# A change to a kernel

A Trainium2 kernel in Tile. Each change is traced through the code before it is run; then its result is given, and at the end why.

## The inputs

From the reference program:

~~~python
kernel_name = 'mk_macaron_d2_jaxref_r8_4ce686'
~~~

The reference program's inputs, by name, type and shape:

~~~text
L0_attn_x: float32 [16, 512, 128]
L0_attn_Wq_down: float32 [128, 1024]
L0_attn_Wk_down: float32 [128, 1024]
L0_attn_Wv_down: float32 [128, 1024]
L0_attn_Wq_up_c: float32 [64, 4]
L0_attn_Wq_up_e: float32 [64, 4]
L0_attn_Wk_up_c: float32 [64, 4]
L0_attn_Wk_up_e: float32 [64, 4]
L0_attn_Wv_up: float32 [64, 8]
L0_attn_Wc: float32 [128, 128]
L0_ffn_gamma_light: float32 [128]
L0_ffn_wq_light: float32 [128, 512]
L0_ffn_wkv_light: float32 [128, 1024]
L0_ffn_wo_light: float32 [512, 128]
L0_ffn_q_routing_token: float32 [128]
L0_ffn_kv_routing_token: float32 [128]
L0_ffn_gamma_heavy: float32 [128]
L0_ffn_wq_heavy: float32 [128, 512]
L0_ffn_wkv_heavy: float32 [1024, 128]
L0_ffn_wo_heavy: float32 [512, 128]
L1_attn_in_proj_weight: float32 [384, 128]
L1_attn_in_proj_bias: float32 [384]
L1_attn_logit_scale: float32 [16, 1, 1]
L1_attn_head_scale: float32 [16, 1, 1]
L1_attn_out_w: float32 [128, 128]
L1_attn_out_b: float32 [128]
L1_ffn_router_weight: float32 [64, 128]
L1_ffn_expert_bias: float32 [64]
L1_ffn_w1: float32 [64, 128, 64]
L1_ffn_w2: float32 [64, 64, 128]
L1_ffn_sw1: float32 [256, 128]
L1_ffn_sw2: float32 [128, 256]
~~~

## The kernel

This version passes the check below. Parts that the changes do not touch are left out, as marked.

~~~python
import math
from contextlib import ExitStack, contextmanager
import concourse.bass as bass
import concourse.tile as tile
from concourse.ap import dram_disjoint_views
from concourse import mybir
from concourse.masks import make_identity
from concourse._compat import with_exitstack
F32 = mybir.dt.float32
FR = mybir.dt.float32r
BF = mybir.dt.bfloat16
I32 = mybir.dt.int32
# ... lines 13 to 16 left out
AX = mybir.AxisListType
PSUM = bass.MemoryType.PSUM
DRAM = bass.MemoryType.DRAM
ET = mybir.EngineType
RT = 0.98
TL = 2
SHM = 0.8
ORD = (ET.Activation, ET.PE)
P = 128
NB = 16
T = 512
NW = T // P
D = 128
EPS = 1e-5
def spread(lists, shares=None):
    shares = shares or [1.0] * len(lists)
    todo = sorted(((k + 0.5) / len(l) * shares[i], i, k) for i, l in enumerate(lists) for k in range(len(l)))
    for _, i, k in todo:
        lists[i][k]()
class Kern:
    def __init__(self, tc, ctx, A, out, stop=6):
# ... lines 38 to 41 left out
        self.dram = ctx.enter_context(tc.tile_pool(name="dram", bufs=1, space=DRAM))
# ... lines 43 to 45 left out
    def ordered(self, *engines):
        traced = self.nc.cur_bb.bb.instructions
        last = traced[-1]
        yield
        traced = self.nc.cur_bb.bb.instructions
        start = next(k for k in reversed(range(len(traced))) if traced[k] is last) + 1
# ... lines 52 to 61 left out
    def psum(self, tag, bufs, shape=(P, 512), dt=F32):
        self.n += 1
        return self.ps.tile(list(shape), dt, tag=tag, name=f"{tag}_{self.n}", bufs=bufs)
    def t(self, pool, shape, dt, tag, bufs=None):
        self.n += 1
        return pool.tile(list(shape), dt, tag=tag, name=f"{tag}_{self.n}", bufs=bufs)
# ... lines 68 to 75 left out
    def setup(self):
        nc, tc, A = self.nc, self.tc, self.A
        c = self.const
        self.ident = c.tile([P, P], F32, name="ident")
        make_identity(nc, self.ident)
        nc.scalar.preload_act_table_set("natural_log_exp_and_others")
        self.x = []
        for b in range(NB):
# ... lines 84 to 86 left out
            self.x.append(xb)
    def stats(self, bs, rms, ws=range(NW)):
        nc = self.nc
        tiles = [(b, w) for b in bs for w in ws]
        n = len(tiles)
        st = self.t(self.sm, [P, n, 6], F32, f"st{n}", 2)
        mv = self.t(self.sm, [P, n, 2], F32, f"mv{n}")
        for i, (b, w) in enumerate(tiles):
# ... lines 95 to 97 left out
        v = self.t(self.sm, [P, k, n], F32, f"v{k}{n}")
        y = self.t(self.sm, [P, k, n], F32, f"y{k}{n}")
        z = self.t(self.sm, [P, k, n], F32, f"z{k}{n}")
        nc.vector.tensor_scalar(v[:, 0, :], mv[:, :, 1], EPS, None, op0=ALU.add)
        if rms:
            u = self.t(self.sm, [P, n], F32, f"u{n}")
            nc.vector.reciprocal(u, v[:, 0, :])
            nc.vector.tensor_mul(u, u, mv[:, :, 1])
            nc.vector.tensor_scalar(v[:, 1, :], u, 1e-24 / D, 2.0 ** 40, op0=ALU.max, op1=ALU.mult)
# ... lines 107 to 110 left out
        nc.vector.tensor_scalar(z, z, -0.5, 1.5, op0=ALU.mult, op1=ALU.add)
        nc.vector.tensor_mul(y, y, z)
        mean, rstd = mv[:, :, 0], y[:, 0, :]
        if not rms:
            return mean, rstd, None
        cs = self.t(self.sm, [P, n], F32, f"cs{n}")
        nc.vector.scalar_tensor_tensor(cs, rstd, 2.0 ** 20, y[:, 1, :], op0=ALU.mult, op1=ALU.mult)
        su = self.t(self.sm, [P, n], F32, f"su{n}")
        nc.vector.scalar_tensor_tensor(su, v[:, 1, :], 2.0 ** -20, y[:, 1, :], op0=ALU.mult, op1=ALU.mult)
        return mean, cs, su
    def ffn_weights(self):
        nc, tc, A, c = self.nc, self.tc, self.A, self.const
        self.W = {}
        with tc.tile_pool(name="wprep", bufs=2, reuse_waits="tile") as wp:
            for kind in ("light", "heavy"):
# ... lines 126 to 137 left out
                for g in range(2):
                    pq = self.psum("s", 2, (64, 512))
# ... lines 140 to 151 left out
                else:
# ... lines 153 to 156 left out
                    for g in range(2):
                        pv = self.psum("s", 2)
# ... lines 159 to 167 left out
                for g in range(2):
                    pm = self.psum("s", 2)
# ... lines 170 to 208 left out
    def ffn_front(self, st, b):
        nc = self.nc
        L = {}
        def norm():
            mean, cs, su = self.stats([b], True)
            L["xh"] = xh = self.t(self.pool, [P, NW, D], F32, "pr", 4)
            for w in range(NW):
                nc.vector.tensor_scalar(xh[:, w, :], self.x[b][:, w, :], mean[:, w:w + 1], cs[:, w:w + 1], op0=ALU.subtract, op1=ALU.mult)
            nc.sync.dma_start(st["xd"][b * T:(b + 1) * T, :].rearrange("(w p) d -> p w d", p=P), xh)
            for r in range(2):
                nc.vector.tensor_copy(st["su"][:, r, b * NW:(b + 1) * NW], su)
        def turn():
            pt = self.psum("tr", 2)
            for w in range(NW):
                nc.tensor.transpose(pt[:, w * P:(w + 1) * P], L["xh"][:, w, :], self.ident)
            L["xT"] = self.t(self.pool, [P, T], F32, "pT", 3)
            nc.scalar.copy(L["xT"], pt)
# ... lines 226 to 233 left out
    def route(self, st):
# ... lines 235 to 237 left out
        bank = self.psum("sm", 1)
        steps = []
        def begin():
            nc.tensor.transpose(bank[:, 0:P], st["su"].rearrange("p r t -> p (r t)"), self.ident)
            R["s"] = self.t(p, [P, P], F32, "rt_s", 1)
            nc.vector.tensor_mul(R["s"], st["s"], bank[:, 0:P])
            R["mx"] = self.t(p, [P, 1], F32, "rt_mx", 1)
            nc.vector.tensor_reduce(R["mx"], R["s"], axis=AX.X, op=ALU.max)
        def begin2():
            pm = bank[0:1, P:2 * P]
# ... lines 248 to 277 left out
        def keys():
            key = self.t(p, [P, P], F32, "rt_key", 1)
# ... lines 280 to 315 left out
        steps = [begin, begin2, begin3]
# ... lines 317 to 321 left out
    def soft(self, U, nh, nk, tag):
# ... lines 323 to 326 left out
        sm = self.t(self.sm, [P, nh], F32, f"{tag}sm")
# ... lines 328 to 337 left out
    def turn(self, pr):
        nc = self.nc
        pt = self.psum("tr", 2)
        for i in range(4):
            nc.tensor.transpose(pt[:, i * P:(i + 1) * P], pr[:, i * P:(i + 1) * P], self.ident)
        pT = self.t(self.pool, [P, 512], F32, "pT", 3)
        nc.vector.tensor_copy(pT, pt)
        return pT
    def pf(self):
        return self.psum("pj", 2, (P, D))
    def light(self, st, b):
        nc = self.nc
        W = self.W["light"]
        L = {}
        def begin():
            xh = self.t(self.pool, [P, NW, D], F32, "xhat2", 2)
            nc.sync.dma_start(xh, st["xd"][b * T:(b + 1) * T, :].rearrange("(w p) d -> p w d", p=P))
            pt = self.psum("tr", 2)
            for w in range(NW):
                nc.tensor.transpose(pt[:, w * P:(w + 1) * P], xh[:, w, :], self.ident)
            L["xT"] = (self.t(self.pool, [P, T], FR, "xTh", 2), self.t(self.pool, [P, T], FR, "xTl", 2))
            self.split(L["xT"][0], L["xT"][1], pt)
            L["v"] = {}
        def proj_v(w):
            tw = slice(w * P, (w + 1) * P)
            pv = self.psum("pj", 2)
# ... lines 364 to 366 left out
        def proj_t(g, h):
            if h == 0:
                L["t", g] = (self.t(self.pool, [P, 4, T], FR, "th", 2), self.t(self.pool, [P, 4, T], FR, "tl", 2))
            pj = self.psum("pj", 2)
# ... lines 371 to 377 left out
        def unit(g, w):
# ... lines 379 to 385 left out
            def turn():
                U["pT"] = self.turn(U["p"])
            def av():
# ... lines 389 to 398 left out
                    nc.vector.tensor_copy(L["at"][:, w - 1:w + 1, 2 * g:2 * g + 2, :], po)
            def out():
                if g == 0 or w % 2 == 0:
                    return
                for w1 in (w - 1, w):
                    pf = self.pf()
                    for c in range(4):
                        nc.tensor.matmul(pf, L["at"][:, w1, c, :], W["wo"][:, c, :], start=(c == 0), stop=(c == 3))
# ... lines 407 to 409 left out
    def heavy(self, st, b):
        nc = self.nc
        W = self.W["heavy"]
        L = {}
        def begin():
            loc, gix, sel = st["routed"]
            xg = self.t(self.pool, [P, 3, D], F32, "xg", 3)
            for i, col in enumerate((gix[:, 0, b:b + 1], gix[:, 0, 16 + b:17 + b], gix[:, 1, 16 + b:17 + b])):
                nc.gpsimd.indirect_dma_start(xg[:, i, :], None, st["xd"], bass.IndirectOffsetOnAxis(col, axis=0))
            L["xg"] = xg
            L["oh"] = self.t(self.pool, [P, T], F32, "xhat2", 2)
            nc.vector.tensor_scalar(L["oh"], self.iota, loc[:, b:b + 1], None, op0=ALU.is_equal)
# ... lines 422 to 431 left out
        def proj_v(j):
            pv = self.psum("pj", 2)
# ... lines 434 to 436 left out
        def proj_t(g):
            pj = self.psum("pj", 2)
# ... lines 439 to 449 left out
        def unit(g):
# ... lines 451 to 455 left out
            def turn():
                U["pT"] = self.turn(U["p"])
            def av():
                if g == 0:
                    L["po"] = self.psum("o", 1)
                for j in range(2):
                    for e in range(2):
                        h = 2 * g + e
                        nc.tensor.matmul(L["po"][64 * e:64 * e + 64, g * P:(g + 1) * P], L["v"][j][:, h * 64:(h + 1) * 64],
                                         U["pT"][:, (2 * e + j) * P:(2 * e + j + 1) * P], start=(j == 0), stop=(j == 1))
                if g == 3:
                    L["at"] = self.t(self.pool, [P, 512], F32, "at", 1)
                    nc.vector.tensor_copy(L["at"], L["po"])
            def out():
# ... lines 470 to 472 left out
                pf = self.pf()
                for c in range(4):
                    nc.tensor.matmul(pf, L["at"][:, c * P:(c + 1) * P], W["wo"][:, c, :], start=(c == 0), stop=(c == 3))
# ... lines 476 to 478 left out
            def add():
# ... lines 480 to 488 left out
    def pipeline(self, parts):
# ... lines 490 to 493 left out
        steps = []
# ... lines 495 to 499 left out
    def ffn(self, tag, gated=False):
        nc, tc = self.nc, self.tc
        with tc.tile_pool(name=f"ffn{tag}", bufs=1, reuse_waits="tile") as self.pool, tc.tile_pool(name=f"ffns{tag}", bufs=3, reuse_waits="tile") as self.sm, self.banks(f"ffn{tag}"):
# ... lines 503 to 564 left out
    def attn(self):
# ... lines 566 to 568 left out
        with tc.tile_pool(name="attn", bufs=1, reuse_waits="tile") as p, tc.tile_pool(name="attns", bufs=3, reuse_waits="tile") as self.sm, self.banks("attn"):
# ... lines 570 to 586 left out
            S = {}
            def front(b):
                L = {}
                def norm():
                    mean, rstd, _ = self.stats([b], False)
                    L["xn"] = self.t(p, [P, NW, D], F32, "xn", 1)
                    for w in range(NW):
                        nc.vector.tensor_scalar(L["xn"][:, w, :], self.x[b][:, w, :], mean[:, w:w + 1], rstd[:, w:w + 1], op0=ALU.subtract, op1=ALU.mult)
                def turn():
                    pt = self.psum("pj", 2)
                    for w in range(NW):
                        nc.tensor.transpose(pt[:, w * P:(w + 1) * P], L["xn"][:, w, :], self.ident)
                    L["x"] = (self.t(p, [P, T], FR, "axh", 1), self.t(p, [P, T], FR, "axl", 1))
                    self.split(L["x"][0], L["x"][1], pt)
                    L["f"] = self.t(p, [P, 2, T], F32, "qk", 1)
                def project(i, m):
                    pa = self.psum("pj", 2)
                    self.mm3(pa, self.AW["qk"[i], m], L["x"])
                    f = L["f"][:, i, :]
                    if m == 0:
                        nc.vector.tensor_mul(f, pa, self.rope[:, 0, :])
                    else:
                        r = self.t(p, [P, T], F32, "rot", 1)
                        nc.vector.tensor_mul(r, pa, self.rope[:, 1, :])
                        nc.gpsimd.tensor_add(f, f, r)
                def project_v():
                    pv = self.psum("pj", 2)
                    for w in range(NW):
                        tw = slice(w * P, (w + 1) * P)
                        self.mm3(pv[:, tw], (L["x"][0][:, tw], L["x"][1][:, tw]), self.AW["v", 0])
                    L["vs"] = self.t(p, [P, NW, NH, 8], F32, "vs", 4)
                    nc.scalar.copy(L["vs"], pv.rearrange("p (w h d) -> p w h d", w=NW, d=8))
# ... lines 619 to 634 left out
            def load(b, hf):
# ... lines 636 to 638 left out
                pq, pk = (S[b]["pd"][i].rearrange("i (d h) t -> (i d) h t", d=8)[:, hs, :].rearrange("r h t -> r (h t)") for i in range(2))
# ... lines 640 to 646 left out
                nc.gpsimd.tensor_copy(va[hf][:, :, :, 0:8], S[b]["vs"][:, :, HH * hf:HH * hf + HH, :])
            def maxima(b, hf):
# ... lines 649 to 651 left out
                steps = []
# ... lines 653 to 665 left out
                def last():
                    pm = self.psum("pj", 2, (32, P))
# ... lines 668 to 675 left out
            def values(b, hf):
# ... lines 677 to 690 left out
                def av(hg, j):
                    if j == 0:
                        o["po", hg] = self.psum("o", 1)
                    for e in range(4):
                        mm(o["po", hg][32 * e:32 * e + 32, j * P:T], V[:, j, 4 * hg + e, :], o[hg, j, e], start=(j == 0), stop=(j == NW - 1))
                def norm(hg):
                    o["yT", hg] = self.t(p, [P, T], F32, "yT", 2)
                    nc.scalar.copy(o["yT", hg], o["po", hg])
                def norm2(hg):
                    pq = self.psum("pj", 2)
                    for i in range(NW):
                        nc.tensor.transpose(pq[:, i * P:(i + 1) * P], o["yT", hg][:, i * P:(i + 1) * P], self.ident)
                    rc = self.t(p, [P, 16], F32, "rc", 2)
                    nc.vector.reciprocal(rc, pq.rearrange("p (g d) -> p g d", d=32)[:, :, 8])
# ... lines 705 to 707 left out
                    nc.vector.tensor_mul(S[b]["Y"][:, :, g0:g0 + 32].rearrange("p i (h d) -> p i h d", d=8),
                                         pq.rearrange("p (i h d) -> p i h d", i=NW, d=32)[:, :, :, 0:8],
                                         rc.rearrange("p (i h) -> p i h", i=NW).unsqueeze(3).to_broadcast([P, NW, 4, 8]))
                steps, late = [], []
                for hg in range(2):
                    for j in range(NW):
                        per = 4 // (NW - j) if j >= 2 else 1
                        steps += [lambda e0=e0, hg=hg, j=j, per=per: exps(hg, j, e0, per) for e0 in range(0, 4, per)]
                        late.append([lambda hg=hg, j=j: av(hg, j)] + ([lambda hg=hg: norm(hg)] if j == NW - 1 else []))
                        if len(late) > LAG:
                            steps += late.pop(0)
                return steps, sum(late, []) + [lambda: norm2(0)], [lambda: norm2(1)]
            def back(b):
                L = S[b]
                def turn():
                    pt = self.psum("pj", 2)
                    for i in range(NW):
                        nc.tensor.transpose(pt[:, i * P:(i + 1) * P], L["Y"][:, i, :], self.ident)
                    L["YT"] = self.t(p, [P, T], F32, "YT", 1)
                    nc.vector.tensor_copy(L["YT"], pt)
                def out():
                    pf = self.psum("pj", 2)
                    for i in range(NW):
                        mm(pf[:, i * P:(i + 1) * P], L["YT"][:, i * P:(i + 1) * P], self.wc, start=True, stop=True)
                    xv = self.x[b].rearrange("p w d -> p (w d)")
                    nc.vector.tensor_add(xv, xv, pf)
                return [turn, out]
            units = [(b, hf) for b in range(NB) for hf in range(2)]
            nu = len(units)
            with self.ordered(*ORD):
                for f in front(0):
                    f()
                for hf in range(2):
                    load(0, hf)
                load_v(0, 0)
                ms, last = maxima(0, 0)
                spread([ms + [last], front(1)])
                load(1, 0)
                ms, last = maxima(0, 1)
                spread([ms + [last], front(2)])
                tail, fr = [], []
                for k, (b, hf) in enumerate(units):
                    vs, l1, l2 = values(b, hf)
                    if k + 3 < nu:
                        load(*units[k + 3])
                    if k + 1 < nu:
                        tail.append(lambda: load_v(*units[k + 1]))
                    if hf == 0:
                        fr = front(b + 3) if b + 3 < NB else []
                    lists, shares = [vs, fr[5 * hf:5 * hf + 5], tail], [1.0, 1.0, 0.6]
                    if k + 2 < nu:
                        ms, last = maxima(*units[k + 2])
                        lists += [ms, [last]]
                        shares += [0.8, 1.8]
                    spread(lists, shares)
                    tail = l1 + l2 + (back(b) if hf == 1 else [])
                for f in tail:
                    f()
    def attn1_weights(self, p):
# ... lines 767 to 775 left out
        self.bo = p.tile([P, D], F32, name="bo")
        nc.sync.dma_start(self.bo, A["L1_attn_out_b"].rearrange("(o e) -> o e", o=1).to_broadcast([P, D]))
# ... lines 778 to 784 stand in the diff
        for k in range(2):
            nc.vector.tensor_copy(self.wiT[:, k * D:(k + 1) * D].rearrange("p (d h) -> p h d", d=8), pt[:, k, :].rearrange("p (h d) -> p h d", d=8))
            nc.vector.tensor_copy(self.bqk[:, k * D:(k + 1) * D].rearrange("p (d h) -> p h d", d=8), self.bi[:, k * D:(k + 1) * D].rearrange("p (h d) -> p h d", d=8))
        nc.vector.tensor_copy(self.wiT[:, 2 * D:], pt[:, 2, :])
        nc.vector.tensor_scalar(self.woT, pt[:, 3, :], hs, None, op0=ALU.mult)
# ... lines 790 to 794 left out
        nc.vector.tensor_scalar(self.qkf[:, 0, :], ls, 2.0 ** 20, None, op0=ALU.mult)
        nc.vector.memset(self.qkf[:, 1, :], 2.0 ** 20)
        self.identb1 = p.tile([P, P], BF, name="identb1")
        nc.vector.tensor_copy(self.identb1, self.ident)
    def attn1(self, gated=False):
        nc, tc = self.nc, self.tc
        mm = nc.tensor.matmul
        NS, CH, H = 3, 256, 16
        NC = NB * T // CH
        LEAD = 8
        with tc.tile_pool(name="attn1", bufs=1, reuse_waits="tile") as p, tc.tile_pool(name="attn1s", bufs=2, reuse_waits="tile") as self.sm, self.banks("attn1"):
            qh = [p.tile([P, H, 2, 2, 64], BF, name=f"qh{i}") for i in range(2)]
            kh = [p.tile([P, H, 2, 64], BF, name=f"kh{i}") for i in range(2)]
            kb = [p.tile([P, H, 2, 2, 64], BF, name=f"kb{i}") for i in range(NS)]
            qp = [p.tile([P, H, 2, 64], BF, name=f"qp{i}") for i in range(NS)]
            vb = [p.tile([P, 2, H, 32], F32, name=f"vb{i}") for i in range(NS)]
            tb = [p.tile([P, 4, 2, 2, 2, 64], BF, name=f"tb{i}") for i in range(2)]
            self.attn1_weights(p)
            cod = self.t(p, [P, 3, 2, 64], F32, "sq", 3)
# ... lines 814 to 830 left out
                nc.gpsimd.memset(vb[i][64:128, :, :, 24:25], 1.0)
            for i in range(2):
# ... lines 833 to 849 stand in the diff
            def front(c):
                L = {}
                steps = []
# ... lines 853 to 859 stand in the diff
                        f3 = L["f"].rearrange("p t k d h -> p (t k) d h")
                        L["sq"] = self.t(p, [P, 4, 8, H], F32, "sq", 3)
                        nc.gpsimd.tensor_mul(L["sq"], f3, f3)
                def norms():
                    f3 = L["f"].rearrange("p t k d h -> p (t k) d h")
                    sq = L["sq"]
                    v = self.t(p, [P, 64], F32, "nv", 2)
                    y = self.t(p, [P, 64], F32, "ny", 2)
                    z = self.t(p, [P, 64], F32, "nz", 2)
                    nc.vector.tensor_reduce(v.rearrange("p (t h) -> p t h", t=4), sq.rearrange("p t d h -> p t h d"), axis=AX.X, op=ALU.add)
                    nc.vector.tensor_scalar(v, v, 1e-24, 2.0 ** 40, op0=ALU.max, op1=ALU.mult)
                    nc.scalar.activation(y, v, AF.Ln)
                    nc.scalar.activation(y, y, AF.Exp, scale=-0.5)
                    nc.vector.tensor_mul(z, y, y)
                    nc.vector.tensor_mul(z, z, v)
                    nc.vector.tensor_scalar(z, z, -0.5, 1.5, op0=ALU.mult, op1=ALU.add)
                    nc.vector.tensor_mul(y, y, z)
                    nc.vector.tensor_mul(y.rearrange("p (t e) -> p t e", t=2), y.rearrange("p (t e) -> p t e", t=2), self.qkf.rearrange("p k h -> p (k h)").unsqueeze(1).to_broadcast([P, 2, 32]))
                    nc.gpsimd.tensor_mul(f3, f3, y.rearrange("p (t h) -> p t h", t=4).unsqueeze(2).to_broadcast([P, 4, 8, H]))
                def parts(i):
                    f4 = L["f"].rearrange("p t k d h -> p t k (d h)")
                    L["p", i] = self.t(p, [P, 2, 2, P], BF, f"part1{i}", (3, 2)[i])
                    nc.scalar.copy(L["p", i], f4)
                    if i == 0:
                        nc.gpsimd.tensor_sub(f4, f4, L["p", 0])
                    else:
                        L["p", 2] = self.t(p, [P, 2, 2, P], BF, "part12", 2)
                        nc.gpsimd.tensor_sub(L["p", 2], f4, L["p", 1])
                def turn(i):
# ... lines 889 to 895 stand in the diff
                    blk = {0: 2, 1: 1, 2: 3}[i]
                    if i == 0:
# ... lines 898 to 903 left out
                def store():
                    pp = self.t(self.dram, [4, 2, 8, H, 2 * 64], BF, "pp", 6)
                    pb = self.t(self.dram, [4, 2, 8, H, 2 * 2 * 64], BF, "pb", 6)
                    nc.sync.dma_start(pp.rearrange("i g d h e -> (d h) (i g) e"), L["tp"].rearrange("p i g t e -> p (i g) (t e)"))
                    nc.sync.dma_start(pb.rearrange("i g d h e -> (d h) (i g) e"), tb[c % 2].rearrange("p i g t a e -> p (i g) (t a e)"))
                    S[c] = (pp, pb)
                return [[lambda: project(0), lambda: project(1)], [norms], [lambda: parts(0)], [lambda: parts(1)],
                        [lambda: turn(0), lambda: turn(1), lambda: turn(2), store]]
            def load_max(c):
                u, r = c // 2 % 2, slice(64 * (c % 2), 64 * (c % 2) + 16)
                pp, pb = S[c]
                nc.sync.dma_start(qh[u][r].rearrange("p h t g e -> p (h t g e)"), pb[0].rearrange("g d h e -> (g d) (h e)"))
                nc.sync.dma_start(kh[u][r].rearrange("p h t e -> p (h t e)"), pp[3].rearrange("g d h e -> (g d) (h e)"))
            def load(c):
# ... lines 918 to 921 left out
                pq = pp.rearrange("i g d h e -> (i g d) (h e)")
                pk = pb.rearrange("i g d h e -> (i g d) (h e)")
                nc.sync.dma_start(q[0:64], pq[16:48].unsqueeze(0).to_broadcast([2, 32, H * 128]))
                nc.sync.dma_start(q[64:96], pq[0:32])
                nc.sync.dma_start(k[0:32], pk[32:48].unsqueeze(0).to_broadcast([2, 16, H * 256]))
                nc.sync.dma_start(k[32:64], pk[16:32].unsqueeze(0).to_broadcast([2, 16, H * 256]))
# ... lines 928 to 934 stand in the diff
                    r = slice(64 * g, 64 * g + 64)
                    nc.vector.tensor_add(vb[u][r, :, :, 16 * g:16 * g + 8], pv[r].rearrange("p t (h d) -> p t h d", d=8),
                                         self.bi[r, 256:384].rearrange("p (h d) -> p h d", d=8).unsqueeze(1).to_broadcast([64, 2, H, 8]))
            def maxima(c):
                u, v, r = c % NS, c // 2 % 2, slice(64 * (c % 2), 64 * (c % 2) + 36)
                mx = self.t(p, [P, H, 2], F32, "mx1", 2)
                steps = []
                def step(h):
# ... lines 943 to 945 left out
                            mm(ps[:, e, t, :], qh[v][r, h + e, t].rearrange("p g e -> p (g e)"), kh[v][r, h + e, t, :], start=True, stop=True)
                    nc.vector.tensor_reduce(mx[:, h:h + 4, :], ps, axis=AX.X, op=ALU.max, negate=True)
# ... lines 948 to 954 stand in the diff
                    for g in range(2):
                        nc.sync.dma_start(qp[u][100 + g:101 + g].rearrange("o h t e -> o (h t) e"), mh[:, 64 * g:64 * g + 64])
                steps.append(last)
                return steps
            def values(c):
                w, s = divmod(c, 8)
                u = c % NS
                o = {}
                steps = []
# ... lines 964 to 970 left out
                def av(q):
                    if q == 0:
                        o["po"] = self.psum("o", 1, (P, 4, 2, 64))
                    for t in range(2):
                        for e in range(4):
                            mm(o["po"][32 * e:32 * e + 32, q, t, :], vb[u][:, t, 4 * q + e, :], o[4 * q][:, e, t, :], start=True, stop=True)
                    if q == 3:
# ... lines 978 to 984 stand in the diff
                    rc = self.t(p, [P, H, 2], F32, "rc1", 2)
                    nc.vector.reciprocal(rc, p4[:, :, :, 8])
# ... lines 987 to 993 stand in the diff
                        YQ[w] = self.t(p, [P, NB, P], F32, "YQ", 1)
                    dst = YQ[w][:, :, 16 * s:16 * s + 16].rearrange("p b (t g n) -> p g t n b", t=2, g=2)
                    src = pt.rearrange("p g (t n b) -> p g t n b", t=2, b=NB)
                    for g in range(2):
                        nc.vector.tensor_copy(dst[:, g], src[:, g])
                for q in range(4):
                    steps.append(lambda q=q: exps(4 * q))
                    if q:
                        steps.append(lambda q=q: av(q - 1))
                steps.append(lambda: av(3))
                return steps, [norm, turn]
# ... lines 1005 to 1011 stand in the diff
                        xv = self.x[b0 + i][:, w, :]
                        nc.vector.tensor_add(xv, xv, pf[:, i, :])
                return [lambda b0=b0: step(b0) for b0 in range(0, NB, 4)]
# ... lines 1015 to 1021 stand in the diff
                for k in range(5):
                    i = c + LEAD - k
                    if 0 <= i < NC:
                        if k == 0:
                            F[i] = front(i)
                        lists.append(F[i][k])
# ... lines 1028 to 1035 stand in the diff
                        load_max(c + 3)
                    if 0 <= c + 2 < NC:
                        load(c + 2)
                        lists.append([lambda: project_v(c + 2)] + maxima(c + 2))
                    nx = []
                    if c >= 0:
# ... lines 1042 to 1047 stand in the diff
                    spread(lists)
                    tail = nx
                    if gated and c >= 0 and c % 8 == 0 and c:
# ... lines 1051 to 1058 stand in the diff
        nc, A = self.nc, self.A
        E = 64
        self.rwT = c.tile([P, E], F32, name="rwT")
        self.sw1T = c.tile([P, 2, P], F32, name="sw1T")
        self.sw2T = c.tile([P, 2, D], F32, name="sw2T")
        self.ebias = c.tile([P, E], F32, name="ebias")
        self.grp = c.tile([P, 16], F32, name="grp")
        self.gbase = c.tile([E, 1024], I16, name="gbase")
        self.io8 = c.tile([E, 8], F32, name="io8")
# ... lines 1068 to 1071 left out
        self.g = dict(keys=[c.tile([E, 1024], F32, name="keys")], sel=[c.tile([P, NW, 66], F32, name=f"sel{i}") for i in range(2)])
        with self.tc.tile_pool(name="mprep", bufs=1, reuse_waits="tile") as wp:
            rw = wp.tile([E, D], F32, name="rw")
# ... lines 1075 to 1079 left out
            nc.sync.dma_start(self.ebias, A["L1_ffn_expert_bias"].rearrange("(o e) -> o e", o=1).to_broadcast([P, E]))
            pt = self.psum("pj", 2, (P, 4, P))
            nc.tensor.transpose(pt[:, 0, 0:E], rw, self.ident[:E, :E])
            for k in range(2):
                nc.tensor.transpose(pt[:, 1 + k, :], s1[:, k, :], self.ident)
            nc.vector.tensor_copy(self.rwT, pt[:, 0, 0:E])
            nc.vector.tensor_copy(self.sw1T, pt[:, 1:3, :])
            pt = self.psum("pj", 2, (P, 2, P))
            for k in range(2):
                nc.tensor.transpose(pt[:, k, :], s2[:, k * P:(k + 1) * P], self.ident)
# ... lines 1090 to 1094 left out
            nc.vector.tensor_reduce(self.grp, g3, axis=AX.X, op=ALU.add)
            gi = wp.tile([E, 1024], I32, name="gi")
# ... lines 1097 to 1101 left out
            ji = wp.tile([E, 8], I32, name="ji")
# ... lines 1103 to 1113 left out
            for m in range(2):
                rt = self.dram.tile([NB * T + 1, 256], F32, name=f"rows{m}")
                nc.sync.dma_start(rt[NB * T:NB * T + 1, :], er)
                self.rows.append(rt)
                self.xTd.append(self.dram.tile([NB, P, T], F32, name=f"xTd{m}"))
        for s in self.g["sel"]:
            nc.vector.memset(s[:, :, E:E + 2], -3e38)
    def moe_clear(self):
        z = self.t(self.pool, [P, 2 * D], F32, "zero", 1)
        self.nc.gpsimd.memset(z, 0.0)
        steps = []
        for pl in self.planes:
            v = pl.rearrange("(p i r) d -> p i (r d)", p=P, r=2)
# ... lines 1127 to 1133 stand in the diff
        tiles = [(b, w) for b in bs for w in ws]
        L = {}
# ... lines 1136 to 1138 left out
        def norm():
            mean, rstd, _ = self.stats(bs, False, ws)
            nm = self.t(self.sm, [P, 4], F32, "gnm")
            nc.vector.scalar_tensor_tensor(nm, mean, -1.0, rstd, op0=ALU.mult, op1=ALU.mult)
            L["xr"] = xr = self.t(g, [P, 4, 256], F32, "xr", 2)
# ... lines 1144 to 1150 stand in the diff
            nc.scalar.copy(L["xT"], pt.rearrange("p (i t) -> p i t", i=4))
            xd = self.xTd[m]
            if len(bs) == 1:
                nc.sync.dma_start(xd[bs[0]], L["xT"].rearrange("p i t -> p (i t)"))
# ... lines 1155 to 1161 stand in the diff
            nc.scalar.activation(sc, pl, AF.Exp, scale=-1.0)
            nc.vector.tensor_scalar(sc, sc, 1.0, None, op0=ALU.add)
            nc.vector.reciprocal(sc, sc)
            nc.gpsimd.tensor_add(sb[:, :, 0:E], sc, self.ebias.unsqueeze(1).to_broadcast([P, 4, E]))
        def choose():
            t8 = self.t(g, [P, 4, 8], F32, "t8", 2)
            rp = self.t(g, [P, 4, 66], F32, "rp", 2)
            for i in range(4):
                nc.vector.max(t8[:, i, :], sb[:, i, 0:E])
# ... lines 1171 to 1174 left out
            nc.vector.tensor_tensor(mk, rp[:, :, 0:E], sb[:, :, 0:E], op=ALU.not_equal)
            if len(bs) == 1:
                nc.sync.dma_start(self.rows[m][bs[0] * T:(bs[0] + 1) * T, :].rearrange("(w p) d -> p w d", p=P), L["xr"])
# ... lines 1178 to 1184 stand in the diff
            k, gb = (v[:, 0] if len(bs) == 1 else v[:, :, 0] for v in (k, gb))
            nc.vector.scalar_tensor_tensor(k, pg, 0.0, gb, op0=ALU.is_gt, op1=ALU.mult)
            nc.vector.tensor_add(k, k, pg)
        return [norm, turn, score, choose, key]
    def select(self, p, R):
        nc = self.nc
        E = 64
        keys = self.g["keys"][0]
        kk = self.t(p, [E, 48], F32, "kk", 1)
        tok = self.t(p, [E, 48], F32, "tok48", 1)
        cand = self.t(p, [E, 48, 8], F32, "cand", 1)
# ... lines 1196 to 1200 left out
        def spell():
            ki = self.t(p, [E, 48], I32, "ki", 1)
            nc.vector.tensor_scalar(kk, kk, 256.0, None, op0=ALU.mult)
            nc.vector.tensor_copy(ki, kk)
            nc.vector.tensor_scalar(ki, ki, 255, None, op0=ALU.bitwise_and)
            bits = self.t(p, [E, 48], F32, "bits", 1)
            nc.vector.tensor_copy(bits, ki)
            nc.vector.tensor_sub(bits, kk, bits)
            nc.vector.tensor_scalar(bits, bits, 1.0 / 32.0, None, op0=ALU.mult)
            bi = self.t(p, [E, 48, 8], I32, "bi", 1)
            for j in range(8):
                nc.vector.tensor_scalar(bi[:, :, j], ki, j, 1, op0=ALU.logical_shift_right, op1=ALU.bitwise_and)
            bf = self.t(p, [E, 48, 8], F32, "bf", 1)
            nc.gpsimd.tensor_sub(cand, bits.unsqueeze(2).to_broadcast([E, 48, 8]), self.io8.unsqueeze(1).to_broadcast([E, 48, 8]))
            nc.vector.tensor_copy(bf, bi)
            nc.vector.tensor_mul(cand, cand, bf)
        def place():
            px = self.psum("sm", 1, (48, E))
            nc.tensor.transpose(px, tok, self.ident[:E, :E])
            tT = self.t(p, [48, E], F32, "tT", 1)
            nc.vector.tensor_scalar(tT, px, -1.0, float(NB * T), op0=ALU.mult, op1=ALU.add)
            pf = self.psum("sm", 1, (P, 8, 3))
            for i, ks in enumerate(((0, 1, 2), (2, 3, 4, 5), (5, 6, 7))):
                for k in ks:
                    o = P - (48 * k - P * i)
                    nc.tensor.matmul(pf[:, :, i], self.shift[:, o:o + P], tT.rearrange("j (g k) -> j k g", k=8)[:, k, :], start=(k == ks[0]), stop=(k == ks[-1]))
            R["tf"] = self.t(p, [P, 24], F32, "tf", 1)
            nc.vector.tensor_copy(R["tf"], pf.rearrange("p g i -> p (g i)"))
# ... lines 1229 to 1232 left out
    def moe(self, m, gated):
        nc, tc = self.nc, self.tc
        E = 64
        mm = nc.tensor.matmul
        rows, planes = self.rows[m], self.planes[m]
        with tc.tile_pool(name=f"moe{m}", bufs=1, reuse_waits="tile") as p, tc.tile_pool(name=f"moes{m}", bufs=4, reuse_waits="tile") as self.sm, self.banks(f"moe{m}"):
            w1 = p.tile([P, E, 64], F32, name="w1")
# ... lines 1240 to 1247 left out
            with self.ordered(*ORD):
                if not gated:
                    gs = [self.gate(m, [b], range(NW)) for b in range(NB)]
                    for _, b, k in sorted((3 * b + k, b, k) for b in range(NB) for k in range(5)):
                        gs[b][k]()
# ... lines 1253 to 1257 left out
                V = [dram_disjoint_views(planes[:], 24) for _ in range(2)]
                U = {}
                done = []
                def gather(g):
                    for i in range(3 * g, 3 * g + 3):
                        nc.gpsimd.indirect_dma_start(G[:, i, :], None, rows, bass.IndirectOffsetOnAxis(R["tix"][:, i:i + 1], axis=0))
                def place(g):
                    s = slice(3 * g, 3 * g + 3)
                    t = lambda n, sh: self.t(p, [P, 3] + sh, F32, n, 2)
                    w = t("pw", [E])
# ... lines 1268 to 1270 left out
                    nc.vector.tensor_reduce(su, w, axis=AX.X, op=ALU.add)
                    nc.vector.tensor_scalar(su, su, 1e-20, None, op0=ALU.add)
                    nc.vector.reciprocal(su, su)
                    nc.vector.tensor_mul(w8, w[:, :, 8 * g:8 * g + 8], self.own)
                    nc.vector.tensor_reduce(pr, w8, axis=AX.X, op=ALU.add)
                    nc.vector.scalar_tensor_tensor(prs[:, s], pr, 0.5, su, op0=ALU.mult, op1=ALU.mult)
                    c8 = G[:, s, 192 + 8 * g:200 + 8 * g]
                    nc.vector.tensor_mul(c8, c8, self.upto)
                    nc.vector.tensor_reduce(rk, G[:, s, 192:200 + 8 * g], axis=AX.X, op=ALU.add)
# ... lines 1280 to 1286 left out
                def turn(g):
                    pt = self.psum("tr", 2, (P, 384))
                    for i in range(3):
                        nc.tensor.transpose(pt[:, i * P:(i + 1) * P], G[:, 3 * g + i, 0:D], self.ident)
                    U[g] = self.t(p, [P, 384], F32, "xs", 2)
                    nc.vector.tensor_copy(U[g], pt)
# ... lines 1293 to 1316 left out
                def shared(b):
                    L = {}
                    def load():
                        L["x"] = self.t(p, [P, T], F32, "sxT", 3)
                        nc.sync.dma_start(L["x"], self.xTd[m][b])
# ... lines 1322 to 1366 left out
    def build(self):
# ... lines 1368 to 1372 left out
        with ExitStack() as right:
            def moe_setup():
                c = right.enter_context(tc.tile_pool(name="c1", bufs=1, reuse_waits="tile", side="right"))
                self.gp = right.enter_context(tc.tile_pool(name="gate", bufs=1, reuse_waits="tile", side="right"))
# ... lines 1377 to 1451 left out
~~~

## The check

Each version is built for the chip and then run in the instruction-level simulator with its race detector on. The run must end, and the outputs must be finite and agree with the reference within bounds. A version can fail by a data race, a semaphore race, a deadlock, NaN or inf, wrong values, a read of memory that it has not written, or a refusal by the build. The simulator fills memory that was never written with NaN and refuses most reads of bytes that still belong to an earlier tile. Tile gives a tile its slot at its first write; tiles of one tag take their slots in the order in which the code first writes them, while other ready work may be reordered; a deadlock over slots is found when the kernel is built.

## Change 1, to the kernel above

~~~diff
--- before.py
+++ after.py
@@ -778,7 +778,7 @@
         self.wiT = p.tile([P, 3 * D], F32, name="wiT")
         self.woT = p.tile([P, D], F32, name="woT")
         self.bqk = p.tile([P, 2 * D], F32, name="bqk")
-        pt = self.psum("pj", 2, (P, 4, P))
+        pt = self.psum("pj", 3, (P, 4, P))
         for k in range(3):
             nc.tensor.transpose(pt[:, k, :], wr[:, k, :], self.ident)
         nc.tensor.transpose(pt[:, 3, :], wo, self.ident)
@@ -833,17 +833,25 @@
                 nc.vector.memset(tb[i], 0.0)
             XT, YQ, S = {}, {}, {}
             def prelude(w):
-                mean, rstd, _ = self.stats(range(NB), False, [w])
-                XT[w] = self.t(p, [P, P, NB], F32, "xT1", 2)
-                for b0 in range(0, NB, 4):
-                    xn = self.t(p, [P, 4, D], F32, "sq", 3)
-                    pt = self.psum("pj", 2)
+                L = {}
+                def begin():
+                    L["mean"], L["rstd"], _ = self.stats(range(NB), False, [w])
+                    XT[w] = self.t(p, [P, P, NB], F32, "xT1", 2)
+                def norm(b0):
+                    L[b0] = xn = self.t(p, [P, 4, D], F32, "sq", 3)
                     for i in range(4):
                         b = b0 + i
-                        nc.vector.tensor_scalar(xn[:, i, :], self.x[b][:, w, :], mean[:, b:b + 1], rstd[:, b:b + 1], op0=ALU.subtract, op1=ALU.mult)
-                        nc.tensor.transpose(pt[:, i * P:(i + 1) * P], xn[:, i, :], self.ident)
+                        nc.vector.tensor_scalar(xn[:, i, :], self.x[b][:, w, :], L["mean"][:, b:b + 1], L["rstd"][:, b:b + 1], op0=ALU.subtract, op1=ALU.mult)
                         nc.gpsimd.tensor_add(self.x[b][:, w, :], self.x[b][:, w, :], self.bo)
+                def turn(b0):
+                    pt = self.psum("pj", 3)
+                    for i in range(4):
+                        nc.tensor.transpose(pt[:, i * P:(i + 1) * P], L[b0][:, i, :], self.ident)
                     nc.scalar.copy(XT[w][:, :, b0:b0 + 4].rearrange("p n b -> p b n"), pt.rearrange("p (b n) -> p b n", b=4))
+                steps = [begin]
+                for b0 in range(0, NB, 4):
+                    steps += [lambda b0=b0: norm(b0), lambda b0=b0: turn(b0)]
+                return steps
             def tokens(c):
                 w, s = divmod(c, 8)
                 return XT[w][:, 16 * s:16 * s + 16, :].rearrange("p n b -> p (n b)")
@@ -853,7 +861,7 @@
                 def project(t):
                     if t == 0:
                         L["f"] = self.t(p, [P, 2, 2, 8, H], F32, "f", 5)
-                    pq = self.psum("pj", 2, (P, 256))
+                    pq = self.psum("pj", 3, (P, 256))
                     mm(pq, tokens(c)[:, t * P:(t + 1) * P], self.wiT[:, 0:256], start=True, stop=True)
                     nc.vector.tensor_add(L["f"][:, t].rearrange("p k d h -> p (k d h)"), pq, self.bqk)
                     if t == 1:
@@ -889,7 +897,7 @@
                     if i == 0:
                         L["tp"] = self.t(p, [P, 4, 2, 2, 64], BF, "tp", 2)
                     tp, t2 = L["tp"], tb[c % 2]
-                    pt = self.psum("pj", 2, (P, 2, 2, 2, 64), BF)
+                    pt = self.psum("pj", 3, (P, 2, 2, 2, 64), BF)
                     for k in range(2):
                         for t in range(2):
                             nc.tensor.transpose(pt[:, k, :, t, :], L["p", i][:, t, k, :], self.identb1)
@@ -928,7 +936,7 @@
                 nc.sync.dma_start(k[64:96], pk[32:64])
             def project_v(c):
                 u = c % NS
-                pv = self.psum("pj", 2, (P, 2, P))
+                pv = self.psum("pj", 3, (P, 2, P))
                 for t in range(2):
                     mm(pv[:, t, :], tokens(c)[:, t * P:(t + 1) * P], self.wiT[:, 256:384], start=True, stop=True)
                 for g in range(2):
@@ -948,7 +956,7 @@
                 for h in range(0, H, 4):
                     steps.append(lambda h=h: step(h))
                 def last():
-                    pm = self.psum("sm", 1, (32, P))
+                    pm = self.psum("pj", 3, (32, P))
                     nc.tensor.transpose(pm, mx.rearrange("p h t -> p (h t)"), self.ident)
                     mh = self.t(p, [32, P], BF, "mh1", 2)
                     nc.vector.tensor_copy(mh, pm)
@@ -978,7 +986,7 @@
                         o["yT"] = self.t(p, [P, 4, P], F32, "yT1", 1)
                         nc.scalar.copy(o["yT"], o["po"].rearrange("p q t e -> p q (t e)"))
                 def norm():
-                    pq = self.psum("pj", 2, (P, 4, P))
+                    pq = self.psum("pj", 3, (P, 4, P))
                     for q in range(4):
                         nc.tensor.transpose(pq[:, q, :], o["yT"][:, q, :], self.ident)
                     p4 = pq.rearrange("p q (e g x) -> p (q e) g x", e=4, g=2)
@@ -987,7 +995,7 @@
                     o["Y"] = self.t(p, [P, 2, D], F32, "Y1", 2)
                     nc.vector.tensor_mul(o["Y"].rearrange("p g (h d) -> p h g d", d=8), p4[:, :, :, 0:8], rc.unsqueeze(3).to_broadcast([P, H, 2, 8]))
                 def turn():
-                    pt = self.psum("pj", 2, (P, 2, P))
+                    pt = self.psum("pj", 3, (P, 2, P))
                     for g in range(2):
                         nc.tensor.transpose(pt[:, g, :], o["Y"][:, g, :], self.ident)
                     if s == 0:
@@ -1005,7 +1013,7 @@
             def back(w):
                 steps = []
                 def step(b0):
-                    pf = self.psum("pj", 2, (P, 4, D))
+                    pf = self.psum("pj", 3, (P, 4, D))
                     for i in range(4):
                         mm(pf[:, i, :], YQ[w][:, b0 + i, :], self.woT, start=True, stop=True)
                     for i in range(4):
@@ -1015,7 +1023,7 @@
             F = {}
             gates = []
             def choices(w):
-                gs = [self.gate(1, range(b0, b0 + 4), [w]) for b0 in range(0, NB, 4)]
+                gs = [self.gate(1, range(b0, b0 + 4), [w], ("pj", 3)) for b0 in range(0, NB, 4)]
                 return [gs[j][k] for _, j, k in sorted((3 * j + k, j, k) for j in range(4) for k in range(5))]
             def fronts(c):
                 lists = []
@@ -1028,8 +1036,9 @@
                 return lists
             with self.ordered(*ORD):
                 nc.scalar.preload_act_table_set("natural_log_exp_and_others")
-                prelude(0)
-                tail = []
+                for f in prelude(0):
+                    f()
+                tail, ahead = [], []
                 for c in range(-LEAD, NC):
                     lists = fronts(c)
                     if 0 <= c + 3 < NC:
@@ -1042,6 +1051,10 @@
                         vs, nx = values(c)
                         lists.append(vs)
                     lists.append(tail)
+                    if c % 8 == 2 and 0 <= c + 14 < NC:
+                        ahead = prelude((c + 14) // 8)
+                    lists.append(ahead[:3])
+                    ahead = ahead[3:]
                     if c >= 0 and gates:
                         lists.append(gates[:3])
                         gates = gates[3:]
@@ -1051,8 +1064,6 @@
                         gates = choices(c // 8 - 1)
                     if c >= 0 and c % 8 == 7:
                         tail = nx + back(c // 8)
-                    if c % 8 == 5 and 0 <= c + 11 < NC:
-                        prelude((c + 11) // 8)
                 for f in tail + (choices(NW - 1) if gated else []):
                     f()
     def moe_weights(self, c):
@@ -1127,7 +1138,7 @@
             for i in range(0, 108, 9):
                 steps.append(lambda v=v, i=i: self.nc.sync.dma_start(v[:, i:i + 9, :], z.unsqueeze(1).to_broadcast([P, 9, 2 * D])))
         return steps
-    def gate(self, m, bs, ws):
+    def gate(self, m, bs, ws, bank=("sm", 1)):
         nc, g = self.nc, self.gp
         E = 64
         mm = nc.tensor.matmul
@@ -1144,7 +1155,7 @@
             for i, (b, w) in enumerate(tiles):
                 nc.scalar.activation(xr[:, i, 0:D], self.x[b][:, w, :], AF.Identity, scale=rstd[:, i:i + 1], bias=nm[:, i:i + 1])
         def turn():
-            pt = self.psum("sm", 1)
+            pt = self.psum(*bank)
             for i in range(4):
                 nc.tensor.transpose(pt[:, i * P:(i + 1) * P], L["xr"][:, i, 0:D], self.ident)
             L["xT"] = self.t(g, [P, 4, P], F32, "gxT", 1)
@@ -1155,7 +1166,7 @@
             else:
                 nc.sync.dma_start(xd[bs[0]:bs[-1] + 1, :, ws[0] * P:(ws[0] + 1) * P].rearrange("b p t -> p b t"), L["xT"])
         def score():
-            pl = self.psum("sm", 1, (P, 4, E))
+            pl = self.psum(*bank, (P, 4, E))
             for i in range(4):
                 mm(pl[:, i, :], L["xT"][:, i, :], self.rwT, start=True, stop=True)
             sc = L["xr"][:, :, 128:192]
@@ -1178,7 +1189,7 @@
             else:
                 nc.sync.dma_start(self.rows[m][0:NB * T].rearrange("(b w p) d -> w p b d", p=P, w=NW)[ws[0], :, bs[0]:bs[-1] + 1, :], L["xr"])
         def key():
-            pg = self.psum("sm", 1, (E, 4, 16))
+            pg = self.psum(*bank, (E, 4, 16))
             for i in range(4):
                 mm(pg[:, i, :], L["xr"][:, i, 192:256], self.grp, start=True, stop=True)
             k, gb = (v.rearrange("e (b w g) -> e b w g", b=NB, w=NW)[:, bs[0]:bs[-1] + 1, ws[0]:ws[-1] + 1, :] for v in (keys, self.gbase))
~~~

### Trace

1. Hunks in order.
- `attn1_weights`: `pt` goes from `pj` 2 to `pj` 3 bufs, shape (P,4,P), one bank.
- `prelude(w)`: one block becomes nine steps: `begin`, then `norm(b0)`, `turn(b0)` for b0 = 0, 4, 8, 12. Touches tags `xT1` (2), `sq` (3), `pj` (3), the n=16 stats tiles, and `self.x`.
- `project`, front `turn`, `project_v`: `pj` 2 to 3.
- `maxima.last`: `pm` moves from `sm` 1 to `pj` 3.
- values `norm`, `turn`, and `back`: `pj` 2 to 3.
- `choices`: passes `("pj", 3)` to `gate`.
- Main loop: `prelude(0)` is run step by step. Later preludes start at `c % 8 == 2` with `w = (c + 14) // 8`, three steps per trip. The old call at `c % 8 == 5` goes.
- `gate`: new argument `bank=("sm", 1)`, used in `turn`, `score` and `key`.

2. PSUM banks. Before, printed attn1 used `pj` 2 and `sm` 1, three banks; now it uses `pj` 3. Each tile is at most one bank: (P,4,P) F32 is 2048 bytes per partition, and the front `turn` tile is 2*2*2*64*2 = 1024 bytes. (32,P) F32 is 512 bytes. The sum over these tags stays at three. The tiles of `exps` and of `maxima.step` are in lines left out, and their tags are not altered by the diff. `self.psum(*bank, (P, 4, E))` expands to tag, bufs, shape, which matches the signature. In `moe` the calls `self.gate(m, [b], range(NW))` keep `sm` 1. No growth here.

3. Operands of the new `turn(b0)`. PE transposes read `L[b0]`, written by `norm(b0)` on VectorE, which stands earlier in the list. ScalarE reads PSUM and writes SBUF, which is legal. `mean` and `rstd` sit in `mv16` and `y116` of `attn1s`, and only preludes use n = 16, so two bufs are enough for one prelude at a time. `self.bo` is added to `self.x` after the stats read in `begin` and after the same tile's `tensor_scalar`. The order is as before.

4. Tag `sq`, three slots: can the split starve it? `L["sq"]` lives from `project(1)` of front i to `norms` one trip later, so at most two are live. The chunks are [begin, n0, t0], [n4, t4, n8], [t8, n12, t12], so one `xn` is live at a time. That gives 2 + 1 = 3 slots, and every fourth tile is written after a release in program order. This closes at exactly three.

5. When must XT[w] be ready? `fronts(c)` uses `i = c + LEAD - k`, so `project` for chunk c+8 runs at trip c. Chunk 8 is projected at c = 0. `prelude(1)` starts at c = -6 (-6 % 8 = 2, (-6+14)//8 = 1) and ends in trip -4. `prelude(2)` starts at c = 2, ends at 4, and is needed at c = 8. `prelude(3)` starts at 10. At c = 18, c + 14 = 32 is not below NC = 32, so it stops. Readiness holds.

6. When may XT[w] start? The tag is `self.t(p, [P, P, NB], F32, "xT1", 2)`, two slots. Readers are `tokens(c)` callers: `project` and `project_v`. The loop appends `[lambda: project_v(c + 2)]` at trip c, and `spread` runs it in that same trip. Chunk 7, the last of w = 0, is read by `project` at c = -1 but by `project_v(7)` at c = 5.
- Old: `prelude(2)` was traced after the lists of trip 5, so after `project_v(7)`. XT[0] was then finished.
- New: `begin` of `prelude(2)` is in trip 2, and the first `turn(0)` copy, the first write of XT[2], is in trip 2 too. XT[0] still has readers `project_v(5)` at c = 3, `project_v(6)` at 4, `project_v(7)` at 5. XT[1] has been written since trip -6 and is read up to `project_v(15)` at c = 13. Both slots are held.

7. Is this only a delay? XT[2]'s first write is `nc.scalar.copy(XT[w][:, :, b0:b0 + 4]...)` on ScalarE. It needs XT[0]'s slot, whose release depends on every traced accessor, so on the PE matmuls of `project_v(7)`. Can PE reach those while ScalarE holds at the copy? The loop is inside `with self.ordered(*ORD)` with `ORD = (ET.Activation, ET.PE)`. The body of `ordered` is partly left out; its name and arguments say that these two engines keep code order.
- At c = 3, `values(3)` ends with `nc.scalar.copy(o["yT"], o["po"]...)` on ScalarE, after the trip-2 copy.
- `norm` of chunk 3 is in `nx`, hence `tail` of trip 4: `nc.tensor.transpose(pq[:, q, :], o["yT"][:, q, :], ...)` on PE reads that yT.
- `project_v(7)` is on PE in trip 5, after that transpose.

The cycle: XT[2] copy (ACT, trip 2) waits for `project_v(7)` (PE, trip 5). That waits in order for chunk 3's `norm` transposes (PE, trip 4), which wait for the yT copy (ACT, trip 3), which waits in order for the XT[2] copy.

8. Could a further resource break the cycle? A third `pj` slot does not help, since the uncopied `pt` only holds one of the three. The uncopied tiles of `turn(4)` and `turn(8)` in trips 3 and 4 would hold more. Slots are taken at first write in code order within the tag, and XT[2] cannot borrow XT[1]'s slot, because XT[1] is needed until trip 13. Could the copy be reordered past the later ScalarE work? The ordering on Activation forbids it. Nothing opens the cycle.

9. The earlier case, w = 1: XT[1] takes the second free slot at c = -6, so there is no stop. The first stop is w = 2, at trip 2.

10. Gate on `pj`: each `gate` tile is consumed inside its own step (`turn` copies it, `score` runs the `Exp` over it, `key` reads `pg`), so it adds no long hold.

11. Weighing. Step 6 is a slot demand that is met on every schedule that keeps code order on ScalarE and PE: a third `xT1` tile while two are still to be read. No data race follows, because the write waits for the release and does not overwrite. The stop comes when slots are allocated as the kernel is built, before any value exists. What remains open is the unseen part of `ordered`. The forecast is a deadlock over the `xT1` slots.

Verdict before the run: it deadlocks (chance of passing: 4 in 100).

### Result

The version deadlocked.

~~~text
DeadlockException: Deadlock detected!
Tile xT1_8901_34094 (needed by I-34266, InstTensorCopy from kernel.py::850) is waiting for a slot of tag 'xT1' of pool 'attn1' (bufs=2); all of that tag's slots are held by xT1_8685_32993, xT1_8710_33129.
If the tiles on a line above must be live at the same time, raise bufs= for their tag or give some of them another tag.
  line 1459, in kernel: with tile.TileContext(nc) as tc:
~~~

## Trying a fix

Steps 6 and 7 found this: waiting `xT1_8901_34094` is `XT[2]`, first written by the copy at line 850, and holders `xT1_8685_32993` and `xT1_8710_33129` are `XT[0]` and `XT[1]`. `prelude(2)` must start in trip 5, keeping `bufs=2` and the split.

~~~diff
--- before.py
+++ after.py
@@ -1052,6 +1052,6 @@
                         lists.append(vs)
                     lists.append(tail)
-                    if c % 8 == 2 and 0 <= c + 14 < NC:
-                        ahead = prelude((c + 14) // 8)
+                    if c % 8 == 5 and 0 <= c + 11 < NC:
+                        ahead = prelude((c + 11) // 8)
                     lists.append(ahead[:3])
                     ahead = ahead[3:]
~~~

In trip 5, `spread` puts `project_v(7)` at 0.5/6 and `turn(0)` at 2.5/3, so the last reader of `XT[0]` precedes the copy. Nine steps fill trips 5, 6 and 7, before `project` reads chunk 16 in trip 8; the same holds from trips -3 and 13. The margin is now exact. Live `sq` tiles stay within three. A second fault over `pj` or the left-out lines remains possible, but no printed line shows one. Chance of passing: 85 in 100.

The patched version passed the check.

The run confirms that starting the prelude in trip 5 ends the deadlock; it does not prove the `pj` and `gate` hunks singly, and the patched version was not run on a chip. The patch cures the fault and gives up the overlap with trips 2 to 4. "`prelude(2)` must start in trip 5" is wider than needed: what has to run after `project_v(7)` is the copy in `turn(0)`. No other printed place needs mending.

## Why change 1 failed

The rule: a rotating tile's first write waits for every use of the tile whose slot it takes, so no such use may itself depend, through data or through an engine's fixed order, on that write. Tracing the write after the last of those uses avoids this. It comes from the slot allocation, which gives a slot at the first write and has only `bufs=2` to give.

The earlier kernel called `prelude((c + 11) // 8)` after `spread(lists)` at `c % 8 == 5`, so the last `project_v` on the old tile was already traced.

On a chip. The build stops while the instructions are being ordered, so no program exists and nothing reaches a chip.

The trace in hindsight. The forecast was right. Step 6 decided it by counting the late `project_v` readers, and step 7 turned that into a cycle. The trip numbers in steps 5, 6 and 9 and the chunks in step 4 recount as stated. Step 4's "closes at exactly three" is a bound and not the count: `spread` puts `norms` at 0.5 and `project(1)` at 0.75 of a trip, so in code order one `L["sq"]` and one `xn` are live. Step 2's count of the printed attn1 banks leaves out tag `o` with one bank, which the diff does not change.

Steps 7 and 8 rested on the partly left-out body of `ordered`, and step 2 left the tiles of `exps` and `maxima.step` open. The failing run settles the tag and the build-time stop. It does not show the path through the yT copy, which stays likely. The patched version passed with the prelude still split and `bufs=2` kept, so no second fault stood behind the first.

To carry over. When a change moves the first write of a rotating tile earlier in a software pipeline, list every use of the tile whose slot it takes, including late ones such as `project_v(c + 2)`. A use traced after the write is a deadlock if it needs, through data or through an engine's fixed order, anything that waits for that write.
